# A change to a kernel

A Trainium2 kernel in Tile. Each change is traced through the code before it is run; then its result is given, and at the end why.

## The inputs

From the reference program:

~~~python
kernel_name = 'mk_seq_preln_d1_jaxref_r4_f75eec'
_drawn_inputs = setup_inputs
def setup_inputs(seed: int=0):
    np.random.seed(seed)
    _w = jnp.asarray
    def _L0_attn_setup():
        import jax, jax.numpy as jnp
        import numpy as np
        D_IN = 256
        D_OUT = 256
        key = jax.random.key(seed)
        kx, kq, kk, kv = jax.random.split(key, 4)
        x = jax.random.normal(kx, (4, 512, D_IN), dtype=jnp.float32)
        s = 1.0 / np.sqrt(D_IN)
        Wq = jax.random.uniform(kq, (D_IN, D_OUT), jnp.float32, -s, s)
        Wk = jax.random.uniform(kk, (D_IN, D_OUT), jnp.float32, -s, s)
        Wv = jax.random.uniform(kv, (D_IN, D_OUT), jnp.float32, -s, s)
        return {'x': x, 'Wq': Wq, 'Wk': Wk, 'Wv': Wv}
    _L0_attn_in = _L0_attn_setup()
    def _L0_ffn_setup():
        import jax, jax.numpy as jnp
        import numpy as np
        B, S, H = (2, 512, 256)
        E_ROUTED = 8
        TOP_K = 2
        I = 512
        key = jax.random.key(seed)
        ks = jax.random.split(key, 9)
        s = 0.02
        return {'x': jax.random.normal(ks[0], (B, S, H), dtype=jnp.float32), 'shared_gate': jax.random.normal(ks[1], (I, H), dtype=jnp.float32) * s, 'shared_up': jax.random.normal(ks[2], (I, H), dtype=jnp.float32) * s, 'shared_down': jax.random.normal(ks[3], (H, I), dtype=jnp.float32) * s, 'gate_w': jax.random.normal(ks[4], (E_ROUTED, H, I), dtype=jnp.float32) * s, 'up_w': jax.random.normal(ks[5], (E_ROUTED, H, I), dtype=jnp.float32) * s, 'down_w': jax.random.normal(ks[6], (E_ROUTED, I, H), dtype=jnp.float32) * s, 'router_w': jax.random.normal(ks[7], (E_ROUTED, H), dtype=jnp.float32) * s, 'routing_bias': jnp.zeros((E_ROUTED,), dtype=jnp.float32)}
    _L0_ffn_in = _L0_ffn_setup()
    _d = {'L0_attn_x': _L0_attn_in['x'], 'L0_attn_Wq': _L0_attn_in['Wq'], 'L0_attn_Wk': _L0_attn_in['Wk'], 'L0_attn_Wv': _L0_attn_in['Wv'], 'L0_ffn_shared_gate': _L0_ffn_in['shared_gate'], 'L0_ffn_shared_up': _L0_ffn_in['shared_up'], 'L0_ffn_shared_down': _L0_ffn_in['shared_down'], 'L0_ffn_gate_w': _L0_ffn_in['gate_w'], 'L0_ffn_up_w': _L0_ffn_in['up_w'], 'L0_ffn_down_w': _L0_ffn_in['down_w'], 'L0_ffn_router_w': _L0_ffn_in['router_w'], 'L0_ffn_routing_bias': _L0_ffn_in['routing_bias']}
    _x0 = _d['L0_attn_x']
    _d['L0_attn_x'] = jax.random.normal(jax.random.fold_in(jax.random.key(seed), 1), (8, 512, 256), dtype=_x0.dtype)
    del _x0
    return _d
def setup_inputs(seed=0):
    import zlib
    import numpy as np
    out = dict(_drawn_inputs(seed))
    spreads = {'L0_ffn_routing_bias': (0.0, 0.8)}
    factors = {'L0_ffn_gate_w': 3.398,
     'L0_ffn_up_w': 3.355,
     'L0_ffn_down_w': 3.355,
     'L0_ffn_router_w': 3.923,
     'L0_ffn_shared_gate': 2.858,
     'L0_ffn_shared_up': 2.692,
     'L0_ffn_shared_down': 2.703}
    for name, (base, spread) in spreads.items():
        noise = np.random.default_rng([zlib.crc32(name.encode()), seed]).standard_normal(out[name].shape)
        drawn = base * np.exp(spread * noise) if base else spread * noise
        out[name] = jnp.asarray(drawn.astype(out[name].dtype))
    for name, factor in factors.items():
        out[name] = (out[name] * factor).astype(out[name].dtype)
    return out
~~~

## The kernel

This version passes the check below.

~~~python
from contextlib import ExitStack
import concourse.bass as bass
import concourse.tile as tile
from concourse import mybir
from concourse.bass import ds, ts
from concourse.masks import make_causal_mask, make_identity, make_upper_triangular
from concourse._compat import with_exitstack
F32 = mybir.dt.float32
I32 = mybir.dt.int32
AF = mybir.ActivationFunctionType
ALU = mybir.AluOpType
AX = mybir.AxisListType
PSUM = bass.MemoryType.PSUM
DRAM = bass.MemoryType.DRAM
P = 128
EPS = 1e-5
MASKED = -1e30
SYNC = mybir.DependencyInfo(mybir.DependencyClass.Sync, mybir.DependencyReason.DATA)
IN_TABLE = "the table's entries are worked out below from counts of tokens, and lie within these bounds for any counts"
@with_exitstack
def kernel_body(
    ctx: ExitStack,
    tc: tile.TileContext,
    x: bass.AP,
    wq: bass.AP,
    wk: bass.AP,
    wv: bass.AP,
    sh_gate: bass.AP,
    sh_up: bass.AP,
    sh_down: bass.AP,
    gate_w: bass.AP,
    up_w: bass.AP,
    down_w: bass.AP,
    router: bass.AP,
    r_bias: bass.AP,
    out: bass.AP,
):
    nc = tc.nc
    B, S, D = x.shape
    E, _, I = gate_w.shape
    TOP = 2
    NT = S // P
    ND = D // P
    NI = I // P
    NALL = B * NT
    T = B * S
    NS = (TOP * T + E * (P - 1)) // P
    OWN = T + P
    SPARE = NS - TOP * T // P
    SURE = TOP * T // P + E // 2
    ROWS = E * OWN + SPARE * P
    WE = 2 * ND * I + NI * D
    W = D + 2
    assert B == E, "each sequence's attention has one expert's weights loaded beside it"
    EARLY = B // 2
    LATE = range(EARLY, B - 1)
    RS = 1.0 / D ** 0.5
    assert D == 256, "the scale of the scores is a power of two, so it goes into a weight exactly"
    const = ctx.enter_context(tc.tile_pool(name="const", bufs=1))
    keep = ctx.enter_context(tc.tile_pool(name="keep", bufs=1))
    small = ctx.enter_context(tc.tile_pool(name="small", bufs=4))
    dram = ctx.enter_context(tc.tile_pool(name="dram", bufs=1, space=DRAM))
    ps_t = ctx.enter_context(tc.tile_pool(name="ps_t", bufs=2, space=PSUM))
    ps_m = ctx.enter_context(tc.tile_pool(name="ps_m", bufs=4, space=PSUM))
    ps_o = ctx.enter_context(tc.tile_pool(name="ps_o", bufs=2, space=PSUM))
    rows_h = dram.tile([ROWS, W], F32, tag="rows_h", name="rows_h")
    rows_y = dram.tile([TOP * T + P, D], F32, tag="rows_y", name="rows_y")
    x2_d = [dram.tile([P, NT, D], F32, tag=f"x2d{b}", name=f"x2d{b}") for b in range(B)]
    sh_d = {b: dram.tile([P, NT, D], F32, tag=f"shd{b}", name=f"shd{b}") for b in range(B) if b not in LATE}
    hT_d = {b: dram.tile([P, ND, S], F32, tag=f"hTd{b}", name=f"hTd{b}") for b in LATE}
    wv_sb = const.tile([P, ND, D], F32, tag="wv", name="wv_sb")
    w_qk = const.tile([P, ND, D], F32, tag="w_qk", name="w_qk")
    r_sb = const.tile([P, ND, E], F32, tag="router", name="r_sb")
    bias_sb = const.tile([P, E], F32, tag="bias", name="bias_sb")
    ident = const.tile([P, P], F32, tag="ident", name="ident")
    make_identity(nc, ident)
    causal = const.tile([P, P], F32, tag="causal", name="causal")
    make_causal_mask(nc, causal, MASKED)
    minus_half = const.tile([P, NT], F32, tag="mhalf", name="minus_half")
    nc.gpsimd.memset(minus_half, -0.5)
    before = const.tile([P, P], F32, tag="before", name="before")
    make_upper_triangular(nc, before, 1.0, diag=False)
    ones = const.tile([P, P], F32, tag="ones", name="ones")
    nc.gpsimd.memset(ones, 1.0)
    order = const.tile([P, NT, E], F32, tag="order", name="order")
    base = const.tile([P, NT, E], F32, tag="base", name="base")
    for e in range(E):
        nc.gpsimd.memset(order[:, :, e : e + 1], float(E - e))
        nc.gpsimd.memset(base[:, :, e : e + 1], float(e * OWN))
    steps = const.tile([P, NALL], F32, tag="steps", name="steps")
    nc.gpsimd.iota(steps, pattern=[[P, NALL]], base=0, channel_multiplier=0,
                   allow_small_or_imprecise_dtypes=True)
    slot_no = const.tile([P, NS], F32, tag="slot_no", name="slot_no")
    nc.gpsimd.iota(slot_no, pattern=[[1, NS]], base=0, channel_multiplier=0,
                   allow_small_or_imprecise_dtypes=True)
    places = const.tile([P, NALL], F32, tag="places", name="places")
    nc.gpsimd.iota(places, pattern=[[TOP * P, NALL]], base=0, channel_multiplier=TOP,
                   allow_small_or_imprecise_dtypes=True)
    zeros = const.tile([P, W], F32, tag="zeros", name="zeros")
    nc.gpsimd.memset(zeros, 0.0)
    nc.gpsimd.memset(zeros[:, D : D + 1], -1.0)
    nc.gpsimd.iota(zeros[:, D + 1 : W], pattern=[[0, 1]], base=TOP * T, channel_multiplier=1,
                   allow_small_or_imprecise_dtypes=True)
    ready = []
    w_all = keep.tile([P, E * WE], F32, tag="w_all", name="w_all")
    w_sh = keep.tile([P, WE], F32, tag="w_sh", name="w_sh")
    def load_expert(dst, g, u, d):
        gu = ND * I
        nc.sync.dma_start(out=dst[:, :gu].rearrange("p (c i) -> p c i", c=ND), in_=g.rearrange("(c p) i -> p c i", p=P))
        nc.sync.dma_start(out=dst[:, gu : 2 * gu].rearrange("p (c i) -> p c i", c=ND), in_=u.rearrange("(c p) i -> p c i", p=P))
        return nc.sync.dma_start(out=dst[:, 2 * gu :].rearrange("p (c h) -> p c h", c=NI), in_=d.rearrange("(c p) h -> p c h", p=P))
    run = keep.tile([P, NT + 1, E], F32, tag="run", name="run")
    nc.gpsimd.memset(run, 0.0)
    hots = [keep.tile([P, NALL, E], F32, tag=f"hot{r}", name=f"hot{r}") for r in range(TOP)]
    tops = [keep.tile([P, NALL], F32, tag=f"top{r}", name=f"top{r}") for r in range(TOP)]
    def stats_of(mv, src, c):
        st = small.tile([P, 6], F32, tag="bnst", name="bnst")
        nc.vector.bn_stats(out=st, in_=src)
        nc.vector.bn_aggr(out=mv[:, c, :], in_=st)
    def rstd_of(rstd, mv):
        n = rstd.shape[1]
        var = small.tile([P, n], F32, tag=f"var{n}", name="var")
        nc.vector.tensor_scalar_add(var, mv[..., 1], EPS)
        nc.gpsimd.tensor_tensor(out=rstd, in0=var, in1=minus_half[:, :n], op=ALU.pow)
    def lands(dma):
        dma = dma.ins
        tc.declare_no_dep(dma, group="dispatched", reason="every token and every blank has rows of its own")
        tc.add_to_no_dep_group("dispatched", dma)
        ready.append(dma)
    def plan_tiles(plan):
        pc = ps_o.tile([P, E], F32, tag="o", name="pc")
        nc.tensor.matmul(pc, lhsT=ones, rhs=run[:, NT, :], start=True, stop=True)
        count = plan.tile([P, E], F32, tag="count", name="count")
        nc.vector.tensor_copy(count, pc)
        blank = plan.tile([P, E], I32, tag="blank", name="blank")
        nc.vector.tensor_tensor(out=blank, in0=count, in1=base[:, 0, :], op=ALU.add)
        for e in range(E):
            row = nc.sync.value_load(blank[0:1, e : e + 1])
            row = nc.s_assert_within(row, e * OWN, e * OWN + T, skip_runtime_bounds_check_because=IN_TABLE)
            lands(nc.sync.dma_start(out=rows_h[ds(row, P), :], in_=zeros))
        more = plan.tile([P, E, NALL], F32, tag="more", name="more")
        nc.vector.tensor_tensor(
            out=more, in0=count.unsqueeze(2).to_broadcast([P, E, NALL]),
            in1=steps.unsqueeze(1).to_broadcast([P, E, NALL]), op=ALU.is_gt,
        )
        tiles = plan.tile([P, E], F32, tag="tiles", name="tiles")
        nc.vector.tensor_reduce(out=tiles, in_=more, axis=AX.X, op=ALU.add)
        ends = plan.tile([P, E], F32, tag="ends", name="ends")
        nc.vector.tensor_tensor_scan(ends, ones[:, :E], tiles, 0.0, ALU.mult, ALU.add)
        by_tile = [P, NS, E]
        past = plan.tile(by_tile, F32, tag="past", name="past")
        nc.vector.tensor_tensor(
            out=past, in0=ends.unsqueeze(1).to_broadcast(by_tile),
            in1=slot_no.unsqueeze(2).to_broadcast(by_tile), op=ALU.is_le,
        )
        whose = plan.tile([P, NS], F32, tag="whose", name="whose")
        nc.vector.tensor_reduce(out=whose, in_=past, axis=AX.X, op=ALU.add)
        nc.vector.tensor_tensor(out=past, in0=past, in1=tiles.unsqueeze(1).to_broadcast(by_tile), op=ALU.mult)
        first = plan.tile([P, NS], F32, tag="first", name="first")
        nc.vector.tensor_reduce(out=first, in_=past, axis=AX.X, op=ALU.add)
        nc.vector.tensor_tensor(out=first, in0=slot_no, in1=first, op=ALU.subtract)
        nc.vector.tensor_scalar(out=first, in0=first, scalar1=float(P), scalar2=None, op0=ALU.mult)
        table = plan.tile([P, 2, NS], I32, tag="table", name="table")
        nc.vector.scalar_tensor_tensor(
            out=table[:, 0, :], in0=whose, scalar=float(OWN), in1=first, op0=ALU.mult, op1=ALU.add
        )
        nc.vector.tensor_scalar(
            out=table[:, 1, :], in0=whose, scalar1=float(E - 1), scalar2=float(WE), op0=ALU.min, op1=ALU.mult
        )
        key = plan.tile([P, NS], F32, tag="key", name="key")
        nc.vector.tensor_scalar(
            out=key, in0=whose, scalar1=-1.0, scalar2=float(E), op0=ALU.mult, op1=ALU.add
        )
        used = plan.tile([P, 1], I32, tag="used", name="used")
        nc.vector.tensor_copy(used, ends[:, E - 1 : E])
        both = plan.tile([P, NALL], F32, tag="both", name="both")
        nc.vector.tensor_tensor(out=both, in0=tops[0], in1=tops[1], op=ALU.add)
        nc.vector.reciprocal(both, both)
        for r in range(TOP):
            nc.vector.tensor_tensor(out=tops[r], in0=tops[r], in1=both, op=ALU.mult)
        return table, key, used
    with ExitStack() as first, ExitStack() as inner:
        beside = first.enter_context(tc.tile_pool(name="beside", bufs=2, side="right"))
        work = inner.enter_context(tc.tile_pool(name="work", bufs=2))
        def fold_qk():
            turned, loaded = [], []
            for n, w in (("q", wq), ("k", wk)):
                t = beside.tile([P, ND, D], F32, tag="hT", name=f"w{n}", bufs=3)
                nc.scalar.dma_start(out=t, in_=w.rearrange("(c p) e -> p c e", p=P))
                loaded.append(t)
            nc.scalar.dma_start(out=wv_sb, in_=wv.rearrange("(c p) e -> p c e", p=P))
            nc.scalar.dma_start(out=r_sb, in_=router.rearrange("(c p) e -> p c e", p=P))
            nc.scalar.dma_start(out=bias_sb, in_=r_bias.to_broadcast([P, E]))
            for n, t in zip("qk", loaded):
                tT = work.tile([P, ND, D], F32, tag="qT", name=f"w{n}T")
                pt = ps_t.tile([P, ND, D], F32, tag="t", name="pt")
                for k in range(ND):
                    for c in range(ND):
                        nc.tensor.transpose(pt[:, k, ts(c, P)], t[:, c, ts(k, P)], ident)
                nc.scalar.copy(tT, pt)
                turned.append(tT)
            wqT, wkT = turned
            for c in range(ND):
                pm = ps_m.tile([P, D], F32, tag="m", name="pm")
                for k in range(ND):
                    nc.tensor.matmul(
                        pm, lhsT=wqT[:, k, ts(c, P)], rhs=wkT[:, k, :],
                        start=(k == 0), stop=(k == ND - 1),
                    )
                nc.scalar.activation(w_qk[:, c, :], pm, AF.Copy, scale=RS)
        def load_x(b):
            t = work.tile([P, NT, D], F32, tag="x", name=f"x{b}", bufs=3)
            last = nc.sync.dma_start(out=t, in_=x[b].rearrange("(c p) d -> p c d", p=P))
            return t, last.ins
        def normalize(row, xb, c, mv, rstd):
            nc.vector.tensor_scalar(
                out=row, in0=xb[:, c, :],
                scalar1=mv[:, c, 0:1], scalar2=rstd[:, c : c + 1],
                op0=ALU.subtract, op1=ALU.mult,
            )
        def turned(rows, dst):
            for k in range(ND):
                pt = ps_t.tile([P, S], F32, tag="t", name="pt")
                for c in range(NT):
                    nc.tensor.transpose(pt[:, ts(c, P)], rows[c][:, ts(k, P)], ident)
                nc.scalar.copy(dst[:, k, :], pt)
        def first_norm(xb):
            mv = small.tile([P, NT, 2], F32, tag="mv", name="mv")
            for c in range(NT):
                stats_of(mv, xb[:, c, :], c)
            rstd = small.tile([P, NT], F32, tag="rstd", name="rstd")
            rstd_of(rstd, mv)
            rows = [work.tile([P, D], F32, tag="xn", name="xn", bufs=4) for c in range(NT)]
            for c in range(NT):
                normalize(rows[c], xb, c, mv, rstd)
            xT = work.tile([P, ND, S], F32, tag="xT", name="xT")
            turned(rows, xT)
            return xT
        def project_q(xT):
            qT = work.tile([P, ND, S], F32, tag="qT", name="qT")
            for m in range(ND):
                pm = ps_m.tile([P, S], F32, tag="m", name="pm")
                for k in range(ND):
                    nc.tensor.matmul(
                        pm, lhsT=w_qk[:, k, ts(m, P)], rhs=xT[:, k, :],
                        start=(k == 0), stop=(k == ND - 1),
                    )
                nc.scalar.copy(qT[:, m, :], pm)
            return qT
        def project_v(xT):
            v = work.tile([P, NT, D], F32, tag="v", name="v")
            for c in range(NT):
                pm = ps_m.tile([P, D], F32, tag="m", name="pm")
                for k in range(ND):
                    nc.tensor.matmul(
                        pm, lhsT=xT[:, k, ts(c, P)], rhs=wv_sb[:, k, :],
                        start=(k == 0), stop=(k == ND - 1),
                    )
                nc.vector.tensor_copy(v[:, c, :], pm)
            return v
        def scores(i, qT, xT):
            n = (i + 1) * P
            sc = ps_m.tile([P, S], F32, tag="m", name="sc")
            for k in range(ND):
                nc.tensor.matmul(
                    sc[:, :n], lhsT=qT[:, k, ts(i, P)], rhs=xT[:, k, :n],
                    start=(k == 0), stop=(k == ND - 1),
                )
            nc.vector.tensor_tensor(out=sc[:, ts(i, P)], in0=sc[:, ts(i, P)], in1=causal, op=ALU.add)
            top = small.tile([P, 1], F32, tag="top", name="top")
            nc.vector.tensor_reduce(out=top, in_=sc[:, :n], axis=AX.X, op=ALU.max, negate=True)
            ex = work.tile([P, S], F32, tag="ex", name="ex")
            tot = small.tile([P, 1], F32, tag="tot", name="tot")
            nc.scalar.activation(ex[:, :n], sc[:, :n], AF.Exp, bias=top, accum_out=tot)
            inv = small.tile([P, 1], F32, tag="inv", name="inv")
            nc.vector.reciprocal(inv, tot)
            return ex, inv
        def attend(xb, i, ex, inv, v, mv, rstd, hn):
            n = (i + 1) * P
            pt = ps_t.tile([P, S], F32, tag="t", name="pt")
            for j in range(i + 1):
                nc.tensor.transpose(pt[:, ts(j, P)], ex[:, ts(j, P)], ident)
            exT = work.tile([P, S], F32, tag="exT", name="exT")
            nc.scalar.copy(exT[:, :n], pt[:, :n])
            av = ps_o.tile([P, D], F32, tag="o", name="av")
            for j in range(i + 1):
                mixed = nc.tensor.matmul(
                    av, lhsT=exT[:, ts(j, P)], rhs=v[:, j, :], start=(j == 0), stop=(j == i)
                )
            summed = nc.vector.scalar_tensor_tensor(
                out=xb[:, i, :], in0=av, scalar=inv, in1=xb[:, i, :], op0=ALU.mult, op1=ALU.add
            )
            stats_of(mv, xb[:, i, :], i)
            rstd_of(rstd[:, i : i + 1], mv[:, i : i + 1, :])
            if i:
                with tc.issue_after(summed.ins):
                    normalize(hn[:, i - 1, :D], xb, i - 1, mv, rstd)
            return mixed.ins
        def route(b, hT, hn):
            pl = ps_o.tile([P, NT, E], F32, tag="o", name="pl")
            for c in range(NT):
                for k in range(ND):
                    nc.tensor.matmul(
                        pl[:, c, :], lhsT=hT[:, k, ts(c, P)], rhs=r_sb[:, k, :],
                        start=(k == 0), stop=(k == ND - 1),
                    )
            wide = [P, NT, E]
            prob = small.tile(wide, F32, tag="prob", name="prob")
            nc.vector.tensor_tensor(out=prob, in0=pl, in1=bias_sb.unsqueeze(1).to_broadcast(wide), op=ALU.add)
            nc.scalar.activation(prob, prob, AF.Exp, scale=-1.0)
            nc.vector.tensor_scalar_add(prob, prob, 1.0)
            nc.vector.reciprocal(prob, prob)
            here = ts(b, NT)
            for r in range(TOP):
                top, hot = tops[r][:, here], hots[r][:, here, :]
                nc.vector.tensor_reduce(out=top, in_=prob, axis=AX.X, op=ALU.max)
                nc.vector.tensor_tensor(
                    out=hot, in0=prob, in1=top.unsqueeze(2).to_broadcast(wide), op=ALU.is_equal
                )
                nc.vector.tensor_tensor(out=hot, in0=hot, in1=order, op=ALU.mult)
                win = small.tile([P, NT], F32, tag="win", name="win")
                nc.vector.tensor_reduce(out=win, in_=hot, axis=AX.X, op=ALU.max)
                nc.vector.tensor_tensor(
                    out=hot, in0=order, in1=win.unsqueeze(2).to_broadcast(wide), op=ALU.is_equal
                )
                if r == 0:
                    nc.vector.tensor_copy(hn[:, :, D], win)
                    nc.vector.tensor_copy(hn[:, :, D + 1], places[:, here])
                    nc.vector.scalar_tensor_tensor(
                        out=prob, in0=hot, scalar=-2.0, in1=prob, op0=ALU.mult, op1=ALU.add
                    )
            mask = small.tile(wide, F32, tag="mask", name="mask")
            nc.vector.tensor_tensor(out=mask, in0=hots[0][:, here, :], in1=hots[1][:, here, :], op=ALU.add)
            if b:
                nc.vector.tensor_copy(run[:, 0, :], run[:, NT, :])
            for c in range(NT):
                nc.vector.tensor_tensor(out=run[:, c + 1, :], in0=run[:, c, :], in1=mask[:, c, :], op=ALU.add)
            pp = ps_o.tile(wide, F32, tag="o", name="pp")
            nc.tensor.matmul(pp, lhsT=before, rhs=mask, start=True, stop=False)
            nc.tensor.matmul(pp, lhsT=ones, rhs=run[:, :NT, :], start=False, stop=True)
            place = small.tile(wide, F32, tag="place", name="place")
            nc.vector.tensor_tensor(out=place, in0=pp, in1=base, op=ALU.add)
            at = small.tile([P, TOP, NT], I32, tag="at", name="at")
            for r in range(TOP):
                pick = small.tile(wide, F32, tag="pick", name="pick")
                nc.vector.tensor_tensor(out=pick, in0=place, in1=hots[r][:, here, :], op=ALU.mult)
                slot = small.tile([P, NT], F32, tag="slot", name="slot")
                nc.vector.tensor_reduce(out=slot, in_=pick, axis=AX.X, op=ALU.add)
                nc.vector.tensor_copy(at[:, r, :], slot)
            return at
        def dispatch(at, hn):
            for c in range(NT):
                for r in range(TOP):
                    lands(nc.gpsimd.indirect_dma_start(
                        out=rows_h[:, :], out_offset=bass.IndirectOffsetOnAxis(ap=at[:, r, c : c + 1], axis=0),
                        in_=hn[:, c, :], in_offset=None,
                    ))
        def shared_beside(b, half, hT):
            n = S // 2
            at = ds(half * n, n)
            gu = ND * I
            hid = beside.tile([P, NI, n], F32, tag="hid", name="hid", bufs=1)
            for m in range(NI):
                pg = ps_m.tile([P, 2, n], F32, tag="m", name="pg")
                for w in range(2):
                    for k in range(ND):
                        nc.tensor.matmul(
                            pg[:, w, :], lhsT=w_sh[:, ds(w * gu + k * I + m * P, P)], rhs=hT[:, k, at],
                            start=(k == 0), stop=(k == ND - 1),
                        )
                sg = beside.tile([P, n], F32, tag="sg", name="sg")
                nc.scalar.activation(sg, pg[:, 0, :], AF.Tanh, scale=0.5)
                nc.vector.scalar_tensor_tensor(
                    out=sg, in0=sg, scalar=1.0, in1=pg[:, 0, :], op0=ALU.add, op1=ALU.mult
                )
                nc.vector.tensor_tensor(out=hid[:, m, :], in0=pg[:, 1, :], in1=sg, op=ALU.mult)
            for j in range(n // P):
                po = ps_o.tile([P, D], F32, tag="o", name="po")
                for m in range(NI):
                    nc.tensor.matmul(
                        po, lhsT=hid[:, m, ts(j, P)], rhs=w_sh[:, ds(2 * gu + m * D, D)],
                        start=(m == 0), stop=(m == NI - 1),
                    )
                sh = beside.tile([P, D], F32, tag="sh", name="sh")
                nc.scalar.activation(sh, po, AF.Copy, scale=0.5)
                nc.sync.dma_start(out=sh_d[b][:, half * (n // P) + j, :], in_=sh)
        xb, _ = load_x(0)
        fold_qk()
        nxt, queued = load_x(1)
        xT = first_norm(xb)
        v = project_v(xT)
        qT = project_q(xT)
        with tc.issue_after(queued):
            queued = load_expert(w_sh, sh_gate, sh_up, sh_down).ins
        waiting = []
        sc = scores(0, qT, xT)
        for b in range(B):
            ahead_x = None
            if b + 2 < B:
                with tc.issue_after(queued):
                    ahead_x, queued = load_x(b + 2)
            ahead_T = first_norm(nxt) if b + 1 < B else None
            with tc.issue_after(queued):
                queued = load_expert(w_all[:, ts(b, WE)], gate_w[b], up_w[b], down_w[b]).ins
            if b == 1:
                for s in range(SPARE):
                    with tc.issue_after(queued):
                        ready.append(nc.sync.dma_start(out=rows_h[ds(E * OWN + s * P, P), :], in_=zeros).ins)
            mv = small.tile([P, NT, 2], F32, tag="mv2", name="mv2")
            rstd = small.tile([P, NT], F32, tag="rstd2", name="rstd2")
            hn = beside.tile([P, NT, W], F32, tag="hn", name="hn")
            for i in range(NT):
                if i + 1 < NT:
                    ahead = scores(i + 1, qT, xT)
                elif ahead_T is not None:
                    qT = project_q(ahead_T)
                    ahead = scores(0, qT, ahead_T)
                mixed = attend(xb, i, *sc, v, mv, rstd, hn)
                sc = ahead
            if ahead_T is not None:
                with tc.issue_after(mixed):
                    v = project_v(ahead_T)
            nc.sync.dma_start(out=x2_d[b], in_=xb)
            hT = beside.tile([P, ND, S], F32, tag="hT", name="hT", bufs=3)
            normalize(hn[:, NT - 1, :D], xb, NT - 1, mv, rstd)
            turned([hn[:, c, :D] for c in range(NT)], hT)
            dispatch(route(b, hT, hn), hn)
            if b in LATE:
                nc.sync.dma_start(out=hT_d[b], in_=hT)
            else:
                waiting += [(b, 0, hT), (b, 1, hT)]
            if b + 1 < B:
                shared_beside(*waiting.pop(0))
                xb, nxt, xT = nxt, ahead_x, ahead_T
        inner.close()
        table, key, used = plan_tiles(ctx.enter_context(tc.tile_pool(name="plan", bufs=1, reuse_waits="tile")))
        while waiting:
            shared_beside(*waiting.pop(0))
    sums = ctx.enter_context(tc.tile_pool(name="sums", bufs=1, side="right", reuse_waits="tile"))
    gu = ND * I
    total = {}
    hT_late = {}
    def bring(b):
        total[b] = sums.tile([P, NT, D], F32, tag=f"total{b}", name=f"total{b}")
        nc.sync.dma_start(out=total[b], in_=x2_d[b])
        if b in LATE:
            if b - EARLY < 2:
                bring_hT(b)
        else:
            sh = sums.tile([P, NT, D], F32, tag="shl", name="shl")
            nc.sync.dma_start(out=sh, in_=sh_d[b])
            nc.vector.tensor_tensor(out=total[b], in0=total[b], in1=sh, op=ALU.add)
    def bring_hT(b):
        hT_late[b] = sums.tile([P, ND, S], F32, tag="hTl", name="hTl", bufs=2)
        nc.sync.dma_start(out=hT_late[b], in_=hT_d[b])
    with tc.tile_pool(name="routed", bufs=2, reuse_waits="tile") as routed:
        last = []
        def fetch(t):
            row = nc.sync.value_load(table[0:1, 0, t : t + 1])
            row = nc.s_assert_within(row, 0, ROWS - P, skip_runtime_bounds_check_because=IN_TABLE)
            h = routed.tile([P, W], F32, tag="h", name="h", bufs=4)
            dma = nc.sync.dma_start(out=h, in_=rows_h[ds(row, P), :])
            if t == 0:
                for other in ready:
                    tc.add_manual_dep(dma.ins, other.name, SYNC, reason="every dispatched row")
            return dma.ins, h
        def turn(h):
            pt = ps_t.tile([P, D], F32, tag="t", name="pt")
            for k in range(ND):
                nc.tensor.transpose(pt[:, ts(k, P)], h[:, ts(k, P)], ident)
            hT = routed.tile([P, D], F32, tag="hTt", name="hTt")
            nc.scalar.copy(hT, pt)
            return hT
        def expert_up(t, hT):
            w = nc.tensor.value_load(table[0:1, 1, t : t + 1])
            w = nc.s_assert_within(w, 0, (E - 1) * WE, skip_runtime_bounds_check_because=IN_TABLE)
            pg = ps_m.tile([P, I], F32, tag="m", name="pg")
            pu = ps_m.tile([P, I], F32, tag="m", name="pu")
            for dst, off in ((pg, 0), (pu, gu)):
                for k in range(ND):
                    nc.tensor.matmul(
                        dst, lhsT=hT[:, ts(k, P)], rhs=w_all[:, ds(w + (off + k * I), I)],
                        start=(k == 0), stop=(k == ND - 1),
                    )
            sg = routed.tile([P, I], F32, tag="sgt", name="sgt")
            nc.scalar.activation(sg, pg, AF.Silu)
            hid = routed.tile([P, I], F32, tag="hidt", name="hidt")
            nc.vector.tensor_tensor(out=hid, in0=pu, in1=sg, op=ALU.mult)
            return w, hid
        def place_of(t, h):
            to = routed.tile([P, 1], I32, tag="to", name="to", bufs=4)
            nc.vector.scalar_tensor_tensor(
                out=to, in0=h[:, D : D + 1], scalar=key[:, t : t + 1], in1=h[:, D + 1 : W],
                op0=ALU.is_equal, op1=ALU.add,
            )
            return to
        def turn_hidden(hid):
            pt = ps_t.tile([P, I], F32, tag="t", name="pt")
            for m in range(NI):
                nc.tensor.transpose(pt[:, ts(m, P)], hid[:, ts(m, P)], ident)
            hidT = routed.tile([P, I], F32, tag="hidT", name="hidT")
            nc.vector.tensor_copy(hidT, pt)
            return hidT
        def expert_down(to, w, hidT):
            po = ps_o.tile([P, D], F32, tag="o", name="po")
            for m in range(NI):
                nc.tensor.matmul(
                    po, lhsT=hidT[:, ts(m, P)], rhs=w_all[:, ds(w + (2 * gu + m * D), D)],
                    start=(m == 0), stop=(m == NI - 1),
                )
            y = routed.tile([P, D], F32, tag="y", name="y", bufs=3)
            nc.scalar.copy(y, po)
            nc.gpsimd.indirect_dma_start(
                out=rows_y[:, :], out_offset=bass.IndirectOffsetOnAxis(ap=to[:, 0:1], axis=0),
                in_=y, in_offset=None,
            )
        AHEAD = 3
        opening, h = fetch(0)
        rows = [h]
        with tc.issue_after(opening):
            rows += [fetch(t)[1] for t in range(1, AHEAD)]
        hT = turn(rows[0])
        pending = None
        for t in range(SURE):
            if t + AHEAD < SURE:
                with tc.issue_after(opening):
                    rows.append(fetch(t + AHEAD)[1])
            if t % 8 == 7:
                with tc.issue_after(opening):
                    bring(t // 8)
            w, hid = expert_up(t, hT)
            to = place_of(t, rows[t])
            if t + 1 < SURE:
                hT = turn(rows[t + 1])
            if pending is not None:
                expert_down(*pending)
            pending = (to, w, turn_hidden(hid))
        expert_down(*pending)
        tiles = nc.values_load(
            used[0:1, 0:1], min_val=TOP * T // P, max_val=NS, skip_runtime_bounds_check_because=IN_TABLE
        )
        with tc.If(tiles > SURE):
            for t in range(SURE, NS):
                rows.append(fetch(t)[1])
            for t in range(SURE, NS):
                w, hid = expert_up(t, turn(rows[t]))
                expert_down(place_of(t, rows[t]), w, turn_hidden(hid))
    final = ctx.enter_context(tc.tile_pool(name="final", bufs=2, reuse_waits="tile"))
    def hidden(b):
        if b not in hT_late:
            bring_hT(b)
        hT = hT_late[b]
        hid = final.tile([P, NI, S], F32, tag="hidl", name="hidl")
        for m in range(NI):
            pg = ps_m.tile([P, S], F32, tag="m", name="pg")
            pu = ps_m.tile([P, S], F32, tag="m", name="pu")
            for dst, off in ((pg, 0), (pu, gu)):
                for k in range(ND):
                    nc.tensor.matmul(
                        dst, lhsT=w_sh[:, ds(off + k * I + m * P, P)], rhs=hT[:, k, :],
                        start=(k == 0), stop=(k == ND - 1),
                    )
            sg = final.tile([P, S], F32, tag="sgl", name="sgl")
            nc.scalar.activation(sg, pg, AF.Silu)
            nc.vector.tensor_tensor(out=hid[:, m, :], in0=pu, in1=sg, op=ALU.mult)
        return hid
    done = [b for b in range(B) if b not in LATE]
    each = -(-len(done) * NT // (len(LATE) - 1))
    early = [(b, c) for b in done for c in range(NT)]
    line = []
    for j, b in enumerate(LATE):
        line += [(b, c) for c in range(NT)]
        if j + 1 < len(LATE):
            line += early[j * each : (j + 1) * each]
    YL = 8
    loaded = {}
    def load_y(i):
        if i < len(line):
            b, c = line[i]
            n = b * NT + c
            loaded[i] = final.tile([P, TOP, D], F32, tag="yl", name="yl", bufs=YL)
            nc.sync.dma_start(
                out=loaded[i], in_=rows_y[ds(n * TOP * P, TOP * P), :].rearrange("(p s) d -> p s d", s=TOP)
            )
    def store(b, c):
        nc.sync.dma_start(out=out[b, ts(c, P), :], in_=total[b][:, c, :])
    def add_y(i):
        b, c = line[i]
        n = b * NT + c
        for r in range(TOP):
            nc.vector.scalar_tensor_tensor(
                out=total[b][:, c, :], in0=loaded[i][:, TOP - 1 - r, :], scalar=tops[r][:, n : n + 1],
                in1=total[b][:, c, :], op0=ALU.mult, op1=ALU.add,
            )
        load_y(i + YL)
        if b not in LATE:
            store(b, c)
    def down(b, hid):
        for c in range(NT):
            po = ps_o.tile([P, D], F32, tag="o", name="po")
            for m in range(NI):
                nc.tensor.matmul(
                    po, lhsT=hid[:, m, ts(c, P)], rhs=w_sh[:, ds(2 * gu + m * D, D)],
                    start=(m == 0), stop=(m == NI - 1),
                )
            nc.vector.tensor_tensor(out=total[b][:, c, :], in0=po, in1=total[b][:, c, :], op=ALU.add)
            store(b, c)
    hid = hidden(LATE[0])
    for i in range(YL):
        load_y(i)
    at = 0
    for j, b in enumerate(LATE):
        for _ in range(NT):
            add_y(at)
            at += 1
        ahead = hidden(b + 1) if b + 1 in LATE else None
        down(b, hid)
        while at < len(line) and line[at][0] not in LATE:
            add_y(at)
            at += 1
        hid = ahead
def kernel(**inputs):
    import numpy as _np
    import concourse.bacc as _bacc
    import concourse.tile as _tile
    from concourse import mybir as _mybir
    from concourse.bass_utils import run_bass_kernel_spmd as _run
    given = {k: _np.asarray(v) for k, v in inputs.items()}
    laid = {
        "x": given["L0_attn_x"],
        "wq": given["L0_attn_Wq"],
        "wk": given["L0_attn_Wk"],
        "wv": given["L0_attn_Wv"],
        "sh_gate": given["L0_ffn_shared_gate"].T,
        "sh_up": given["L0_ffn_shared_up"].T,
        "sh_down": given["L0_ffn_shared_down"].T,
        "gate_w": given["L0_ffn_gate_w"],
        "up_w": given["L0_ffn_up_w"],
        "down_w": given["L0_ffn_down_w"],
        "router": given["L0_ffn_router_w"].T,
        "r_bias": given["L0_ffn_routing_bias"].reshape(1, -1),
    }
    nc = _bacc.Bacc("TRN2", target_bir_lowering=False, num_devices=1)
    arrays, args = {}, []
    for name, a in laid.items():
        a = _np.ascontiguousarray(a)
        arrays[f"in_{name}_dram"] = a
        args.append(nc.dram_tensor(f"in_{name}_dram", a.shape, _mybir.dt.from_np(a.dtype), kind="ExternalInput").ap())
    out = nc.dram_tensor("out_0_dram", given["L0_attn_x"].shape, F32, kind="ExternalOutput").ap()
    with _tile.TileContext(nc) as tc:
        kernel_body(tc, *args, out)
    r = _run(nc, [arrays], core_ids=[0])
    return r.results[0]["out_0_dram"]
~~~

## The check

Each version is built for the chip and then run in the instruction-level simulator with its race detector on. The run must end, and the outputs must be finite and agree with the reference within bounds. A version can fail by a data race, a semaphore race, a deadlock, NaN or inf, wrong values, a read of memory that it has not written, or a refusal by the build. The simulator fills memory that was never written with NaN and refuses most reads of bytes that still belong to an earlier tile. Tile gives a tile its slot at its first write; tiles of one tag take their slots in the order in which the code first writes them, while other ready work may be reordered; a deadlock over slots is found when the kernel is built.

## Change 1, to the kernel above

~~~diff
--- before.py
+++ after.py
@@ -47,7 +47,8 @@
     NS = (TOP * T + E * (P - 1)) // P
     OWN = T + P
     SPARE = NS - TOP * T // P
-    SURE = TOP * T // P + E // 2
+    MEAN = TOP * T // P + E // 2
+    SURE = MEAN - 2
     ROWS = E * OWN + SPARE * P
     WE = 2 * ND * I + NI * D
     W = D + 2
@@ -458,7 +459,7 @@
         def fetch(t):
             row = nc.sync.value_load(table[0:1, 0, t : t + 1])
             row = nc.s_assert_within(row, 0, ROWS - P, skip_runtime_bounds_check_because=IN_TABLE)
-            h = routed.tile([P, W], F32, tag="h", name="h", bufs=4)
+            h = routed.tile([P, W], F32, tag="h", name="h", bufs=6)
             dma = nc.sync.dma_start(out=h, in_=rows_h[ds(row, P), :])
             if t == 0:
                 for other in ready:
@@ -468,7 +469,7 @@
             pt = ps_t.tile([P, D], F32, tag="t", name="pt")
             for k in range(ND):
                 nc.tensor.transpose(pt[:, ts(k, P)], h[:, ts(k, P)], ident)
-            hT = routed.tile([P, D], F32, tag="hTt", name="hTt")
+            hT = routed.tile([P, D], F32, tag="hTt", name="hTt", bufs=4)
             nc.scalar.copy(hT, pt)
             return hT
         def expert_up(t, hT):
@@ -488,7 +489,7 @@
             nc.vector.tensor_tensor(out=hid, in0=pu, in1=sg, op=ALU.mult)
             return w, hid
         def place_of(t, h):
-            to = routed.tile([P, 1], I32, tag="to", name="to", bufs=4)
+            to = routed.tile([P, 1], I32, tag="to", name="to", bufs=8)
             nc.vector.scalar_tensor_tensor(
                 out=to, in0=h[:, D : D + 1], scalar=key[:, t : t + 1], in1=h[:, D + 1 : W],
                 op0=ALU.is_equal, op1=ALU.add,
@@ -498,7 +499,7 @@
             pt = ps_t.tile([P, I], F32, tag="t", name="pt")
             for m in range(NI):
                 nc.tensor.transpose(pt[:, ts(m, P)], hid[:, ts(m, P)], ident)
-            hidT = routed.tile([P, I], F32, tag="hidT", name="hidT")
+            hidT = routed.tile([P, I], F32, tag="hidT", name="hidT", bufs=4)
             nc.vector.tensor_copy(hidT, pt)
             return hidT
         def expert_down(to, w, hidT):
@@ -522,7 +523,7 @@
         hT = turn(rows[0])
         pending = None
         for t in range(SURE):
-            if t + AHEAD < SURE:
+            if t + AHEAD <= MEAN:
                 with tc.issue_after(opening):
                     rows.append(fetch(t + AHEAD)[1])
             if t % 8 == 7:
@@ -530,21 +531,32 @@
                     bring(t // 8)
             w, hid = expert_up(t, hT)
             to = place_of(t, rows[t])
-            if t + 1 < SURE:
-                hT = turn(rows[t + 1])
+            hT = turn(rows[t + 1])
             if pending is not None:
                 expert_down(*pending)
             pending = (to, w, turn_hidden(hid))
-        expert_down(*pending)
         tiles = nc.values_load(
             used[0:1, 0:1], min_val=TOP * T // P, max_val=NS, skip_runtime_bounds_check_because=IN_TABLE
         )
-        with tc.If(tiles > SURE):
-            for t in range(SURE, NS):
-                rows.append(fetch(t)[1])
-            for t in range(SURE, NS):
-                w, hid = expert_up(t, turn(rows[t]))
-                expert_down(place_of(t, rows[t]), w, turn_hidden(hid))
+        def go_on(t, hT, pending):
+            with tc.If(tiles > t) as another:
+                now = pending
+                for s in range(t, NS if t == MEAN else t + 1):
+                    if MEAN <= s < NS - 1:
+                        rows.append(fetch(s + 1)[1])
+                    w, hid = expert_up(s, hT)
+                    to = place_of(s, rows[s])
+                    if s + 1 < NS:
+                        hT = turn(rows[s + 1])
+                    expert_down(*now)
+                    now = (to, w, turn_hidden(hid))
+                if t < MEAN:
+                    go_on(t + 1, hT, now)
+                else:
+                    expert_down(*now)
+            with another.Else():
+                expert_down(*pending)
+        go_on(SURE, hT, pending)
     final = ctx.enter_context(tc.tile_pool(name="final", bufs=2, reuse_waits="tile"))
     def hidden(b):
         if b not in hT_late:
~~~

### Trace

1. The diff in its order.
   - Constants: `MEAN` takes the old formula and `SURE = MEAN - 2`.
   - Tags in `routed`: `h` goes 4→6 slots, `hTt` 2→4, `to` 4→8, `hidT` 2→4.
   - Prefetch: `if t + AHEAD <= MEAN`.
   - Loop: `turn(rows[t + 1])` becomes unconditional.
   - Tail: the closing `expert_down(*pending)` and the single `tc.If` are removed. A recursive `go_on` takes their place, with nested `If`/`Else` at 66, 67 and 68 reading `rows`, `hT` and `pending` across block edges.
   - No PSUM pool, bank count or semaphore is written by hand.

2. Constants. T = 4096, so TOP*T//P = 64. NS = (8192 + 1016)//128 = 71 and SPARE = 7. MEAN = 64 + 4 = 68 and SURE = 66. `bring(t // 8)` fires at t = 7, 15, ..., 63, which gives b = 0..7, so all eight totals are still brought although the loop ends at 65.

3. Prefetch indices. The opening fetches 0, 1, 2. Trip t = 0 fetches 3, a middle trip t = 30 fetches 33, and the last trip t = 65 fetches 68, since 68 <= 68. Every trip passes the test, so `rows` holds 0..68. On the last trip `turn(rows[66])` reads an existing entry. Index alignment holds because each call appends exactly one entry.

4. Do the unconditional fetches of 66..68 read valid rows when only 64 or 65 tiles are used? For such t, every `ends` value is <= `slot_no`, so `whose` = 8 and the row is 8*OWN + (t − total)*128. With total = 64 and t = 68 this is spare tile 4, within the seven written by `rows_h[ds(E * OWN + s * P, P), :]` at b = 1. These stores are in `ready`, and fetch 0 takes a Sync dependency on each. Later fetches in the main loop sit behind `opening` through `issue_after` on the same engine, so they are issued after that wait. The bound ROWS − P is spare tile 6, which is not exceeded.

5. If a spare tile is computed, where does its output go? `key` = E − 8 = 0, the blank's column D holds −1, and `is_equal` gives 0, so `to` is TOP*T + p, the dump rows. `tops` never weighs those rows. The weight offset is clamped by `min` with E − 1. No live token is touched.

6. Branch by branch.
   - tiles = 64..66: the outer test fails, and `another.Else()` runs `expert_down(*pending)` for tile 65.
   - tiles = 67: up(66), turn(67), down(65), now = 66; the inner test `tiles > 67` fails and its Else does down(66).
   - tiles = 68: up(67), turn(68), down(66); the Else at 68 does down(67).
   - tiles >= 69: the loop runs s = 68, 69, 70. s = 68 fetches 69, does up(68), turn(69), down(67). s = 69 fetches 70, does up(69), turn(70), down(68). s = 70 has no fetch and no turn, does down(69), and the trailing `expert_down(*now)` does 70.

   Each tile is put down exactly once on each path. The parameter `pending` and local `now` are distinct, so the Else receives the value before the If, not the one rebuilt inside it.

7. Slots across blocks: could a tile held until the outermost If ends starve a tag? Take the worst reading, in which tiles made outside a block keep their slots through that block.
   - `h`: 66, 67, 68 from outside, then 69, 70: five of six.
   - `hTt`: 66 (outer), 67 (first If), 68 (second If), 69 (innermost) fill four. 70 is written by `turn(rows[70])`, after `expert_up(69, ...)`, the last reader of 69, in the same block; 69's slot is free by then.
   - `hidT`: 65, 66, 67, 68 fill four. The hidden tile of 69 is written after `expert_down` of 68 in the same innermost block, and that of 70 follows down(69).
   - `to`: 65..70 is six of eight.

   No cycle arises, even on this harsh reading.

8. The tags left at their old counts: `sgt`, `hidt` and `y`. Each is written and last read within one block, or finished before the If, so none crosses an edge. In PSUM, `pt` (ps_t, 2), `pg`/`pu` (ps_m, 4) and `po` (ps_o, 2) are likewise consumed within the helper that makes them. Eight banks remain eight.

9. The register `w` of tile 65 is loaded on TensorE outside the If and read in both arms. `w` of 66 is loaded in the first If and read there, and again deeper or in the nested Else. Load dominates use on every path, and few are live at once. `tiles` comes from `values_load` on `used`, which `plan_tiles` wrote long before; moving it ahead of the last down changes no operand.

10. Do reads of `rows_y` in `load_y` follow the scatter now placed in an Else? The scatter still writes the tracked `rows_y` tile inside a Tile block, and Tile generates the semaphores for those accesses. The fetched `h` of 67 and 68 may have no reader on the Else path, but the DMA that wrote each is itself an accessor on which its release depends. So `final`, which reuses that memory, has something to wait for. How waits merge over two arms is not in the printed lines; nothing there shows a lost one.

11. Space in bytes per partition, rounded: `keep` 113,056; `const` about 8,100; `small` about 3,700; `plan` about 5,100; `sums` 32,768 + 4,096 + 8,192 = 45,056. `routed`: h 6 × 1,056 = 6,336, hTt 4,096, sgt 4,096, hidt 4,096, to 256, hidT 8,192, y 3,072, together 30,144. The total is about 205,200. The Trainium skill's SBUF page gives about 208 KiB usable, 212,992, so more than 7 KiB is left.

12. Operands: no helper's instruction changes, so engine and memory pairings stay as they were. The Else directly follows its If at each level, as required, and nested Ifs are an offered form.

13. Weighing. No certain fault appears. The riskiest access is the read of `pending` and `hT` across nested arms. It is closed by `go_on(t + 1, hT, now)` with the separate `expert_down(*pending)` in the Else, and by the raised slot counts, which fit exactly. The remaining doubt is Tile's wait handling over If/Else. The forecast is that the version passes.

Verdict before the run: it passes the check (chance of passing: 77 in 100).

### Result

The version deadlocked.

~~~text
DeadlockException: Deadlock detected!
Tile hTt_5733 (needed by I-5715, BassTileConditionalBlock from kernel.py::542) is waiting for a slot of tag 'hTt' (without tag= or offset=, a tile's tag is its name) of pool 'routed' (bufs=4); only 2 of that tag's slots are held (by hTt_5652, hTt_5696), but this control-flow block can't start until as many are free as its body uses.
If the tiles on a line above must be live at the same time, raise bufs= for their tag or give some of them another tag.
  line 662, in kernel: with _tile.TileContext(nc) as tc:
~~~

## Trying a fix

Step 7 of the trace counted only `hTt` tiles 66 to 69, letting 70 reuse a slot of 69. The message refuses this harsh count: 2 of the 4 slots are held, by hTt_5652 and hTt_5696, and the block I-5715, which needs hTt_5733, still cannot start. So its body wants more than the 2 left. The spacing of the ids suggests tiles 66 and 67 held and 68, 69 and 70 inside, likely the block `tiles > 67`. The change set this off: nested blocks keep tiles alive across their edges, with `bufs=4`. The repair must supply slots for `hTt` 66 to 70 together, and a sixth if 65 is still held. `hidT` has the same slip: 65 is held and 66 to 70 are made inside, which is six against four. More slots keep the nesting intact.

~~~diff
--- before.py
+++ after.py
@@ -470,5 +470,5 @@
             for k in range(ND):
                 nc.tensor.transpose(pt[:, ts(k, P)], h[:, ts(k, P)], ident)
-            hT = routed.tile([P, D], F32, tag="hTt", name="hTt", bufs=4)
+            hT = routed.tile([P, D], F32, tag="hTt", name="hTt", bufs=6)
             nc.scalar.copy(hT, pt)
             return hT
@@ -500,5 +500,5 @@
             for m in range(NI):
                 nc.tensor.transpose(pt[:, ts(m, P)], hid[:, ts(m, P)], ident)
-            hidT = routed.tile([P, I], F32, tag="hidT", name="hidT", bufs=4)
+            hidT = routed.tile([P, I], F32, tag="hidT", name="hidT", bufs=6)
             nc.vector.tensor_copy(hidT, pt)
             return hidT
~~~

Six slots cover every `hTt` from 65 to 70 and every `hidT` from 65 to 70, without reuse inside the blocks. `routed` grows by 2,048 + 4,096 to 36,288 bytes, below the 36,864 that `final` takes in its place afterwards, so space holds. The remaining risk is how nested blocks count `sgt`, `hidt` and `y`, each read within its own block, or a fault in the waits over both arms. A pass is likelier than not. Chance of passing: 77 in 100.

The patched version passed the check.

The pass confirms that the two raised counts together let the version build and agree with the reference, though the patched version was not run on a chip. The patch cures the fault for the check: the nested blocks and prefetches stay, and the price is 6,144 bytes per partition. No run tried either count alone, so the need for six `hidT` slots, or for a sixth `hTt` slot, is not proven.

## Why change 1 failed

The deciding rule is in the message: a control-flow block "can't start until as many are free as its body uses". Before the change the kernel had one `tc.If`, and its body made its own `hTt` and `hidT` tiles through `turn(rows[t])` and `turn_hidden(hid)`, with none carried in. That body made three of each, for tiles 68 to 70, with two slots per tag, and the build took it, so the need at entry is not always the plain number of tiles that a body makes. How reuse inside a body is credited in general, and why the outermost block was not stopped first, is not printed.

On a chip. The build stops while the instructions are being ordered, so no program exists and nothing reaches a chip.

The trace in hindsight. Step 7 is wrong for `hTt`. It closed with "69's slot is free by then" and "No cycle arises, even on this harsh reading". It counted slots as tiles are written in turn inside a running body, while the message puts the test at the block's entry.

The same step's `hidT` count rests on the same reuse and is unsafe, though no run shows whether four slots would have stopped the build there too. Its counts for `h` (five of six) and `to` (six of eight) hold and were left alone.

Step 13 relied on "the raised slot counts, which fit exactly", so it fails with step 7, and so does the forecast. Its remaining doubt, the wait handling over If/Else, was not where the build stopped, and the patched version passed with those arms unchanged. Steps 3 to 6, on indices and arms, agree with the printed code.

To carry over. When tiles are carried into nested `tc.If` bodies, count per tag at each block's entry the tiles held across the edge plus those its whole body makes, nested bodies included, and, to be safe, do not credit a slot freed midway in the body. A tag whose tiles never cross an edge, such as `sgt`, passed with fewer slots than that sum. Before raising `bufs=`, check that the pool still fits its space.
